# A change to a kernel

A Trainium2 kernel in Tile for eight cores. Each change is traced through the code before it is run; then its result is given, and at the end why.

## The inputs

From the reference program:

~~~python
kernel_name = 'mk_hybrid_d1_jaxref_r4_d764dd'
~~~

The reference program's inputs, by name, type and shape, before any split over the cores:

~~~text
L0_attn_a_x: bfloat16 [2, 2048, 256]
L0_attn_a_W_qkv: bfloat16 [256, 768]
L0_attn_a_b_qkv: bfloat16 [768]
L0_attn_a_ln_w: bfloat16 [256]
L0_attn_a_ln_b: bfloat16 [256]
L0_attn_b_W_q: bfloat16 [256, 256]
L0_attn_b_b_q: bfloat16 [256]
L0_attn_b_W_k: bfloat16 [256, 256]
L0_attn_b_b_k: bfloat16 [256]
L0_attn_b_W_v: bfloat16 [256, 256]
L0_attn_b_b_v: bfloat16 [256]
L0_attn_b_W_o: bfloat16 [256, 256]
L0_attn_b_b_o: bfloat16 [256]
L0_ffn_Wg: bfloat16 [256, 8]
L0_ffn_bg: bfloat16 [8]
L0_ffn_W1: bfloat16 [8, 256, 512]
L0_ffn_b1: bfloat16 [8, 512]
L0_ffn_W2: bfloat16 [8, 512, 256]
L0_ffn_b2: bfloat16 [8, 256]
~~~

## The kernel

This version passes the check below.

~~~python
import ml_dtypes
import numpy as np
import concourse.bass as bass
import concourse.tile as tile
from concourse import mybir
BF = mybir.dt.bfloat16
F32 = mybir.dt.float32
U32 = mybir.dt.uint32
ALU = mybir.AluOpType
ACTF = mybir.ActivationFunctionType
AX = mybir.AxisListType
T = 2048
D = 256
C = 256
E = 8
H = 512
def input_shard_spec():
    return {}
def _tables():
    a = np.arange(128)[:, None]
    b = np.arange(128)[None, :]
    band = ((b >= a - 64) & (b <= a - 1)).astype(np.float32) / 128.0
    tri = np.zeros((128, 128), np.float32)
    tri[:64, :64] = (b >= a)[:64, :64] / 128.0
    ident = np.eye(128, dtype=np.float32)
    blk = (a // 16 == b // 16).astype(np.float32)
    blk17 = np.repeat((a // 16 == np.arange(8)[None, :]).astype(np.float32), 17, axis=1)
    shared = np.concatenate([ident, band, tri, blk, blk17], axis=1).astype(ml_dtypes.bfloat16)
    first = band.copy()
    first[:64] = 0.0
    mask0 = np.stack([first] + [band] * 7)
    n = np.arange(8)[:, None] * C + np.arange(C)[None, :]
    dec = np.exp(-n.astype(np.float64) / T)
    decp = np.ascontiguousarray(dec.reshape(8, 2, 128).transpose(0, 2, 1)).astype(np.float32)
    decp = np.concatenate([decp, (1e-6 / decp.astype(np.float64)).astype(np.float32)], axis=2)
    iota = np.tile(np.arange(8, dtype=np.float32)[None, None, :], (8, 128, 1))
    mine = np.concatenate([decp, iota, mask0.astype(np.float32)], axis=2)
    return shared, np.ascontiguousarray(mine)
def kernel(tc, ins, outs):
    nc = tc.nc
    x = ins["L0_attn_a_x"]
    out = outs[0]
    shared_np, mine_np = _tables()
    shared_d = nc.inline_tensor(shared_np, name="c_shared")
    mine_d = nc.inline_tensor(mine_np, name="c_mine")
    from contextlib import ExitStack
    with ExitStack() as st:
        cp = st.enter_context(tc.sbuf_pool(name="const", bufs=1))
        wp = st.enter_context(tc.sbuf_pool(name="work", bufs=2))
        hp = st.enter_context(tc.sbuf_pool(name="hid", bufs=9))
        ps_h = st.enter_context(tc.psum_pool(name="psh", bufs=2))
        ps_o = st.enter_context(tc.psum_pool(name="pso", bufs=2))
        ps_m = st.enter_context(tc.psum_pool(name="psm", bufs=4))
        nc.scalar.preload_act_table_set("gelu_and_others")
        pid = nc.sync.partition_id()
        row0 = pid * C
        haloff = ((pid + 7) % 8) * C + 192
        xs = [cp.tile([128, 2, D], BF, name=f"xs{b}") for b in range(2)]
        halo = cp.tile([128, D], BF, name="halo")
        wqkv = cp.tile([128, 2, 768], BF, name="wqkv")
        shared = cp.tile([128, 648], BF, name="shared")
        mine = cp.tile([128, 140], F32, name="mine")
        dec, iota, mask0 = mine[:, 0:4], mine[:, 4:12], mine[:, 12:140]
        browa = cp.tile([6, 128], BF, name="browa")
        brow = cp.tile([34, 128], BF, name="brow")
        wg = cp.tile([128, 2, E], BF, name="wg")
        w1 = cp.tile([128, E, 2, H], BF, name="w1")
        w2 = cp.tile([128, E, 4, D], BF, name="w2")
        b2 = cp.tile([8, D], BF, name="b2")
        wraw = cp.tile([128, 4, 2, D], BF, name="wraw")
        bkr = cp.tile([1, D], BF, name="bkr")
        lnw = cp.tile([128, D], BF, name="lnw")
        lnb = cp.tile([128, D], BF, name="lnb")
        bva = cp.tile([1, D], BF, name="bva")
        bvb = cp.tile([128, D], BF, name="bvb")
        bob = cp.tile([128, D], BF, name="bob")
        bgb = cp.tile([128, E], BF, name="bgb")
        def bcast(name, n, lo=0):
            return ins[name][:].unsqueeze(0)[:, lo : lo + n].broadcast_to([128, n])
        nc.scalar.dma_start(out=shared[:], in_=shared_d[:, :])
        nc.scalar.dma_start(out=browa[0:6, :], in_=ins["L0_attn_a_b_qkv"].rearrange("(j p) -> j p", p=128))
        nc.scalar.dma_start(out=wqkv[:], in_=ins["L0_attn_a_W_qkv"].rearrange("(k p) n -> p k n", p=128))
        nc.scalar.dma_start(out=brow[0:32, :], in_=ins["L0_ffn_b1"].rearrange("e (j p) -> (e j) p", p=128))
        nc.scalar.dma_start(out=brow[32:34, :], in_=ins["L0_attn_b_b_q"].rearrange("(j p) -> j p", p=128))
        nc.gpsimd.dma_start(out=bva[:], in_=ins["L0_attn_a_b_qkv"][512:768].unsqueeze(0))
        nc.gpsimd.dma_start(out=lnb[:], in_=bcast("L0_attn_a_ln_b", D))
        nc.gpsimd.dma_start(out=lnw[:], in_=bcast("L0_attn_a_ln_w", D))
        for b in range(2):
            nc.sync.dma_start(
                out=xs[b][:], in_=x[b, bass.ds(row0, C), :].rearrange("(n p) d -> p n d", p=128)
            )
            nc.sync.dma_start(out=halo[64 * b : 64 * b + 64, :], in_=x[b, bass.ds(haloff, 64), :])
        nc.sync.dma_start(out=mine[:], in_=mine_d[bass.ds(pid, 1), :, :].rearrange("o p f -> p (o f)"))
        nc.sync.dma_start(out=wg[:], in_=ins["L0_ffn_Wg"].rearrange("(k p) e -> p k e", p=128))
        nc.sync.dma_start(out=bgb[:], in_=bcast("L0_ffn_bg", E))
        for e in range(0, E, 2):
            nc.sync.dma_start(
                out=w1[:, e : e + 2], in_=ins["L0_ffn_W1"][e : e + 2].rearrange("e (k p) h -> p e k h", p=128)
            )
            if e == 0:
                nc.sync.dma_start(out=b2[:], in_=ins["L0_ffn_b2"][:, :])
            nc.sync.dma_start(
                out=w2[:, e : e + 2], in_=ins["L0_ffn_W2"][e : e + 2].rearrange("e (k p) d -> p e k d", p=128)
            )
        nc.sync.dma_start(out=bvb[:], in_=bcast("L0_attn_b_b_v", D))
        nc.sync.dma_start(out=bob[:], in_=bcast("L0_attn_b_b_o", D))
        nc.sync.dma_start(out=bkr[:], in_=ins["L0_attn_b_b_k"][:].unsqueeze(0))
        for i, nm in enumerate("qkvo"):
            nc.sync.dma_start(
                out=wraw[:, i], in_=ins["L0_attn_b_W_" + nm].rearrange("(o p) c -> p o c", p=128)
            )
        ident = shared[:, 0:128]
        band = shared[:, 128:256]
        tri = shared[0:64, 256:320]
        blk = shared[:, 384:512]
        blk17 = shared[:, 512:648]
        ones = cp.tile([1, 128], BF, name="ones")
        nc.vector.memset(ones[:], 1.0)
        warm = cp.tile([128, 256], BF, name="warm")
        nc.vector.memset(warm[:], 0.0)
        sBs = [cp.tile([64, 128], BF, name=f"sB{i}") for i in range(2)]
        for sb in sBs:
            nc.gpsimd.memset(sb[:], 0.0)
        mhalf = cp.tile([128, 2], F32, name="mhalf")
        nc.vector.memset(mhalf[:], -0.5)
        bvd = cp.tile([128, 2, D], F32, name="bvd")
        def warm_up(n):
            pw = ps_h.tile([128, 256], F32, name="pwarm", tag="ph")
            for i in range(n):
                nc.tensor.matmul(pw[:], warm[:, 0:128], warm[:], start=True, stop=True)
        bqk = cp.tile([128, 6], F32, name="bqk")
        bcol = cp.tile([128, 34], F32, name="bcol")
        def bias_cols(dst, src, n):
            pt = ps_m.tile([128, n], BF, name="pt_b", tag="m")
            nc.tensor.transpose(pt[:], src[:], ident[0:n, 0:n])
            nc.vector.tensor_copy(dst[:], pt[:])
        wT = cp.tile([128, 4, 2, D], BF, name="wT")
        def weight_T():
            for i in range(4):
                pt = ps_m.tile([128, 2, D], BF, name="pt_w", tag="m")
                for k in range(2):
                    for o in range(2):
                        nc.tensor.transpose(
                            pt[:, k, 128 * o : 128 * o + 128], wraw[:, i, o, 128 * k : 128 * k + 128], ident
                        )
                nc.scalar.copy(wT[:, i], pt[:])
                yield
        def evac(eng, dst, src):
            if eng == "act":
                nc.scalar.copy(dst, src)
            else:
                nc.vector.tensor_copy(dst, src)
        def ln_stats(srcs, tag):
            n = len(srcs)
            mv = wp.tile([128, n, 2], F32, name="mv", tag="mv" + tag)
            rs = wp.tile([128, n], F32, name="rs", tag="rs" + tag)
            bs = wp.tile([128, n, 6], F32, name="bs", tag="bs" + tag)
            for i, s in enumerate(srcs):
                nc.vector.bn_stats(bs[:, i], s)
            for i in range(n):
                nc.vector.bn_aggr(mv[:, i], bs[:, i])
            nc.vector.tensor_scalar_add(rs[:], mv[:, :, 1], 1e-5)
            nc.gpsimd.tensor_tensor(rs[:], rs[:], mhalf[:, 0:n], ALU.pow)
            return mv, rs
        def normalize(dst, src, mv, rs, i):
            nc.vector.tensor_scalar(dst, src, mv[:, i, 0:1], rs[:, i : i + 1], ALU.subtract, ALU.mult)
        xnT = cp.tile([128, 2, 2, 320], BF, name="xnT")
        def halo_ln():
            mv, rs = ln_stats([halo[:]], "h")
            yield
            hn = wp.tile([128, D], BF, name="hn")
            normalize(hn[:], halo[:], mv, rs, 0)
            yield
            pt = ps_m.tile([128, 2, 128], BF, name="pt_h", tag="m")
            for k in range(2):
                nc.tensor.transpose(pt[:, k], hn[:, 128 * k : 128 * k + 128], ident)
            nc.scalar.copy(xnT[:, :, :, 0:64], pt[:].rearrange("p k (b t) -> p k b t", b=2))
            yield
        def transpose2(tile, dst, eng):
            if eng == "both":
                pts = [ps_m.tile([128, 2, 128], BF, name="pt_x", tag="m") for k in range(2)]
                for n in range(2):
                    for k in range(2):
                        nc.tensor.transpose(pts[k][:, n], tile(n, k), ident)
                nc.vector.tensor_copy(dst[:, 0], pts[0][:].rearrange("p n t -> p (n t)"))
                nc.scalar.copy(dst[:, 1], pts[1][:].rearrange("p n t -> p (n t)"))
            else:
                pt = ps_m.tile([128, 2, 2, 128], BF, name="pt_x", tag="m")
                for n in range(2):
                    for k in range(2):
                        nc.tensor.transpose(pt[:, k, n], tile(n, k), ident)
                evac(eng, dst, pt[:].rearrange("p k n t -> p k (n t)"))
        def ln_T(srcs, dst, tag, eng):
            mv, rs = ln_stats(srcs, tag)
            yield
            xns = []
            for n in range(2):
                xn = wp.tile([128, D], BF, name="xn", tag=f"xn{n}{tag}")
                normalize(xn[:], srcs[n], mv, rs, n)
                xns.append(xn)
            yield
            transpose2(lambda n, k: xns[n][:, 128 * k : 128 * k + 128], dst, eng)
            yield
        x1 = [cp.tile([128, 2, D], F32, name=f"x1_{b}") for b in range(2)]
        def attn_a(b, eng):
            yield from ln_T(
                [xs[b][:, n] for n in range(2)], xnT[:, :, b, 64:320], "a", "both" if b == 0 else "act"
            )
            qT = wp.tile([128, 2, C], BF, name="qT")
            kT = wp.tile([128, 2, 320], BF, name="kT")
            for j in range(2):
                pq = ps_m.tile([128, C], F32, name="pq", tag="m")
                for k in range(2):
                    nc.tensor.matmul(
                        pq[:], wqkv[:, k, 128 * j : 128 * j + 128], xnT[:, k, b, 64:320],
                        start=(k == 0), stop=(k == 1),
                    )
                nc.scalar.activation(qT[:, j], pq[:], ACTF.Identity, bias=bqk[:, j : j + 1])
                pk = ps_m.tile([128, 320], F32, name="pk", tag="m")
                for k in range(2):
                    nc.tensor.matmul(
                        pk[:], wqkv[:, k, 256 + 128 * j : 384 + 128 * j], xnT[:, k, b, :],
                        start=(k == 0), stop=(k == 1),
                    )
                if eng == "act":
                    nc.scalar.activation(kT[:, j], pk[:], ACTF.Identity, bias=bqk[:, 2 + j : 3 + j])
                else:
                    nc.vector.tensor_scalar_add(kT[:, j], pk[:], bqk[:, 2 + j : 3 + j])
            yield
            v = wp.tile([128, 3, D], BF, name="v")
            for n in range(3):
                m = 128 if n < 2 else 64
                pv = ps_m.tile([128, D], F32, name="pv", tag="m")
                for k in range(2):
                    nc.tensor.matmul(
                        pv[0:m], xnT[:, k, b, 128 * n : 128 * n + m], wqkv[:, k, 512:768],
                        start=(k == 0), stop=False,
                    )
                nc.tensor.matmul(pv[0:m], ones[:, 0:m], bva[:], start=False, stop=True)
                nc.scalar.copy(v[0:m, n], pv[0:m])
            yield
            xlb = wp.tile([128, 2, D], F32, name="xlb")
            for n in range(2):
                nc.gpsimd.tensor_tensor(xlb[:, n], xs[b][:, n], lnb[:], ALU.add)
            sAs = []
            for n in range(2):
                sc = ps_m.tile([128, 192], F32, name="sc", tag="m")
                for k in range(2):
                    nc.tensor.matmul(
                        sc[:, 0:128], kT[:, k, 128 * n : 128 * n + 128], qT[:, k, 128 * n : 128 * n + 128],
                        start=(k == 0), stop=(k == 1),
                    )
                for k in range(2):
                    nc.tensor.matmul(
                        sc[0:64, 128:192], kT[:, k, 128 * n + 128 : 128 * n + 192],
                        qT[:, k, 128 * n + 64 : 128 * n + 128], start=(k == 0), stop=(k == 1),
                    )
                sA = wp.tile([128, 128], BF, name="sA", tag=f"sA{n}")
                sAs.append(sA)
                nc.vector.tensor_tensor(sA[:], sc[:, 0:128], mask0 if n == 0 else band, ALU.mult)
                nc.vector.tensor_tensor(sBs[n][:, 64:128], sc[0:64, 128:192], tri, ALU.mult)
            yield
            pos = []
            for n in range(2):
                po = ps_m.tile([128, D], F32, name="po", tag="m")
                nc.tensor.matmul(po[:], sAs[n][:], v[:, n], start=True, stop=False)
                nc.tensor.matmul(po[:], sBs[n][:], v[0:64, n + 1], start=False, stop=True)
                pos.append(po)
            yield
            mv, rs = ln_stats([po[:] for po in pos], "o")
            ts = []
            for n in range(2):
                t = wp.tile([128, D], F32, name="t_o", tag=f"t_o{n}")
                nc.vector.scalar_tensor_tensor(t[:], pos[n][:], mv[:, n, 0:1], lnw[:], ALU.subtract, ALU.mult)
                ts.append(t)
            yield
            for n in range(2):
                nc.vector.scalar_tensor_tensor(
                    x1[b][:, n], ts[n][:], rs[:, n : n + 1], xlb[:, n], ALU.mult, ALU.add
                )
            yield
        class Ffn:
            def __init__(self, src, dst):
                self.src, self.dst, self.h, self.open = src, dst, {}, []
                self.xT = wp.tile([128, 2, C], BF, name="xT")
                self.G = wp.tile([128, 2, 8], F32, name="G")
                self.acc = wp.tile([128, 2, D], F32, name="acc")
            def pre(self, eng):
                xT, G = self.xT, self.G
                yield from ln_T(self.src, xT[:], "f", eng)
                pl = ps_m.tile([128, 2, 8], F32, name="pl", tag="m")
                for n in range(2):
                    for k in range(2):
                        nc.tensor.matmul(
                            pl[:, n], xT[:, k, 128 * n : 128 * n + 128], wg[:, k], start=(k == 0), stop=(k == 1)
                        )
                lg = wp.tile([128, 2, 8], F32, name="lg")
                nc.vector.tensor_tensor(lg[:], pl[:], bgb[:].unsqueeze(1).broadcast_to([128, 2, 8]), ALU.add)
                top = wp.tile([128, 2, 8], F32, name="top")
                idx = wp.tile([128, 2, 8], U32, name="idx")
                d = wp.tile([128, 2, 8], F32, name="d")
                for n in range(2):
                    nc.vector.max(top[:, n], lg[:, n])
                nc.vector.tensor_tensor(d[:], top[:], top[:, :, 0:1].broadcast_to([128, 2, 8]), ALU.subtract)
                th = wp.tile([128, 2, 8], F32, name="th")
                nc.scalar.activation(th[:], d[:], ACTF.Tanh, scale=0.1)
                for n in range(2):
                    nc.vector.max_index(idx[:, n], top[:, n], lg[:, n])
                idf = wp.tile([128, 2, 2], F32, name="idf")
                nc.vector.tensor_copy(idf[:], idx[:, :, 0:2])
                yield
                eq = wp.tile([128, 2, 2, 8], F32, name="eq")
                nc.vector.tensor_tensor(
                    eq[:], iota.unsqueeze(1).unsqueeze(1).broadcast_to([128, 2, 2, 8]),
                    idf[:].unsqueeze(3).broadcast_to([128, 2, 2, 8]), ALU.is_equal,
                )
                ex = wp.tile([128, 2, 8], F32, name="ex")
                nc.vector.tensor_scalar(ex[:], th[:], -1.0, 1.0, ALU.mult, ALU.add)
                nc.vector.reciprocal(ex[:], ex[:])
                nc.vector.tensor_scalar(ex[:], ex[:], 2.0, -1.0, ALU.mult, ALU.add)
                z = wp.tile([128, 2], F32, name="z")
                nc.vector.reduce_sum(z[:], ex[:], axis=AX.X)
                den = wp.tile([128, 2], F32, name="den")
                nc.vector.scalar_tensor_tensor(den[:], z[:], 1e-9, ex[:, :, 1], ALU.mult, ALU.add)
                nc.vector.tensor_scalar_add(den[:], den[:], 1.0)
                g = wp.tile([128, 2, 2], F32, name="g")
                nc.vector.reciprocal(g[:, :, 0], den[:])
                nc.vector.tensor_tensor(g[:, :, 1], g[:, :, 0], ex[:, :, 1], ALU.mult)
                yield
                Gb = wp.tile([128, 2, 8], BF, name="Gb")
                nc.vector.tensor_tensor(
                    eq[:], eq[:], g[:].unsqueeze(3).broadcast_to([128, 2, 2, 8]), ALU.mult
                )
                nc.vector.tensor_tensor(G[:], eq[:, :, 0], eq[:, :, 1], ALU.add)
                nc.gpsimd.tensor_copy(Gb[:], G[:])
                self.Gb = Gb
                yield
            def bias2(self, ns=(0, 1)):
                pg = ps_m.tile([8, 2, 128], BF, name="pg", tag="m")
                for n in range(2):
                    nc.tensor.transpose(pg[:, n], self.Gb[:, n], ident)
                gT = wp.tile([8, 2, 128], BF, name="gT")
                nc.vector.tensor_copy(gT[:], pg[:])
                yield
                pb = ps_m.tile([128, 2, D], F32, name="pb", tag="m")
                lo, hi = ns[0], ns[-1] + 1
                for n in ns:
                    nc.tensor.matmul(pb[:, n], gT[:, n], b2[:], start=True, stop=True)
                nc.vector.tensor_tensor(self.acc[:, lo:hi], self.acc[:, lo:hi], pb[:, lo:hi], ALU.add)
                yield
            def layer1(self, e, jps=(0, 1)):
                if 0 in jps:
                    self.h[e] = hp.tile([128, 4, C], BF, name="hT")
                hT = self.h[e]
                for jp in jps:
                    ph = ps_h.tile([128, 2, C], F32, name="ph", tag="ph")
                    for j in range(2):
                        hb = 2 * jp + j
                        for k in range(2):
                            nc.tensor.matmul(
                                ph[:, j], w1[:, e, k, 128 * hb : 128 * hb + 128], self.xT[:, k],
                                start=(k == 0), stop=(k == 1),
                            )
                    for j in range(2):
                        hb = 2 * jp + j
                        nc.scalar.activation(
                            hT[:, hb], ph[:, j], ACTF.Gelu, bias=bcol[:, 4 * e + hb : 4 * e + hb + 1]
                        )
            def layer2(self, e, ns=(0, 1), close=True):
                hT = self.h[e]
                if not self.open:
                    self.po = ps_o.tile([128, 2, D], F32, name="po2", tag="o")
                for n in ns:
                    for hb in range(4):
                        nc.tensor.matmul(
                            self.po[:, n], hT[:, hb, 128 * n : 128 * n + 128], w2[:, e, hb],
                            start=(hb == 0), stop=(hb == 3),
                        )
                    self.open.append(n)
                if not close:
                    return
                for n in self.open:
                    o = self.dst[n] if e == E - 1 else self.acc[:, n]
                    a = self.src[n] if e == 0 else self.acc[:, n]
                    nc.vector.scalar_tensor_tensor(
                        o, self.po[:, n], self.G[:, n, e : e + 1], a, ALU.mult, ALU.add
                    )
                self.open = []
        x2 = [cp.tile([128, 2, D], F32, name=f"x2_{b}") for b in range(2)]
        x3 = [cp.tile([128, 2, D], F32, name=f"x3_{b}") for b in range(2)]
        x2b = [cp.tile([128, 2, D], F32, name=f"x2b_{b}") for b in range(2)]
        yo = [cp.tile([128, n * D], BF, name=f"yo_{i}") for i, n in enumerate((2, 1, 1))]
        every = [cp.tile([128, 8, n * D], BF, name=f"every{i}") for i, n in enumerate((2, 1, 1))]
        comp = [cp.tile([128, 2, 17], F32, name=f"comp{b}") for b in range(2)]
        kvall = [cp.tile([128, 8, 34], F32, name=f"kvall{b}") for b in range(2)]
        def attn_b(b, gather):
            xT = wp.tile([128, 2, C], BF, name="xTb")
            yield from ln_T([x2[b][:, n] for n in range(2)], xT[:], "b", "both")
            for n in range(2):
                nc.gpsimd.tensor_tensor(x2b[b][:, n], x2[b][:, n], bob[:], ALU.add)
            vv = wp.tile([128, 2, 2, 129], BF, name="vv")
            for g in range(2):
                nc.gpsimd.tensor_copy(vv[:, :, g, 128:129], dec[:, 0:2].unsqueeze(2))
            kf = wp.tile([128, 2, D], BF, name="kf")
            for n in range(2):
                pkv = ps_m.tile([128, 2, D], F32, name="pkv", tag="m")
                for k in range(2):
                    nc.tensor.matmul(
                        pkv[:, 0], xT[:, k, 128 * n : 128 * n + 128], wT[:, 1, k, :], start=(k == 0), stop=False
                    )
                nc.tensor.matmul(pkv[:, 0], ones[:], bkr[:], start=False, stop=True)
                for k in range(2):
                    nc.tensor.matmul(
                        pkv[:, 1], xT[:, k, 128 * n : 128 * n + 128], wT[:, 2, k, :], start=(k == 0), stop=(k == 1)
                    )
                nc.scalar.activation(kf[:, n], pkv[:, 0], ACTF.Relu)
                nc.vector.scalar_tensor_tensor(
                    vv[:, n, :, 0:128], pkv[:, 1].rearrange("p (g f) -> p g f", g=2), dec[:, n : n + 1],
                    bvd[:, n].rearrange("p (g f) -> p g f", g=2), ALU.mult, ALU.add,
                )
            yield
            pkk = ps_m.tile([128, 2, 129], F32, name="pkk", tag="m")
            for g in range(2):
                for n in range(2):
                    nc.tensor.matmul(
                        pkk[:, g], kf[:, n, 128 * g : 128 * g + 128], vv[:, n, g], start=(n == 0), stop=(n == 1)
                    )
            tm = wp.tile([128, 2, 128], F32, name="tm")
            nc.vector.tensor_tensor(
                tm[:], pkk[:, :, 0:128], blk.unsqueeze(1).broadcast_to([128, 2, 128]), ALU.mult
            )
            nc.vector.tensor_copy(comp[b][:, :, 16:17], pkk[:, :, 128:129])
            nc.vector.reduce_sum(
                comp[b][:, :, 0:16], tm[:].rearrange("p g (h e) -> p g e h", e=16), axis=AX.X
            )
            gather(b, kvall[b][:], comp[b][:].rearrange("p g e -> p (g e)"))
            yield
            qf = wp.tile([128, 2, C], BF, name="qf")
            for j in range(2):
                pq = ps_m.tile([128, C], F32, name="pqb", tag="m")
                for k in range(2):
                    nc.tensor.matmul(
                        pq[:], wT[:, 0, k, 128 * j : 128 * j + 128], xT[:, k], start=(k == 0), stop=(k == 1)
                    )
                nc.scalar.activation(qf[:, j], pq[:], ACTF.Relu, bias=bcol[:, 32 + j : 33 + j])
            yield
            kv = wp.tile([128, 2, 17], F32, name="kv")
            nc.vector.reduce_sum(
                kv[:].rearrange("p g e -> p (g e)"), kvall[b][:].rearrange("p r f -> p f r"), axis=AX.X
            )
            kvb = wp.tile([128, 2, 136], BF, name="kvb")
            nc.vector.tensor_tensor(
                kvb[:].rearrange("p g (h e) -> p g h e", e=17),
                blk17.rearrange("p (h e) -> p h e", e=17).unsqueeze(1).broadcast_to([128, 2, 8, 17]),
                kv[:].unsqueeze(2).broadcast_to([128, 2, 8, 17]), ALU.mult,
            )
            yield
            obs = []
            for n in range(2):
                pn = ps_m.tile([128, 2, 8, 17], F32, name="pn", tag="m")
                for g in range(2):
                    nc.tensor.matmul(
                        pn[:, g], qf[:, g, 128 * n : 128 * n + 128],
                        kvb[:, g].rearrange("p (h e) -> p h e", e=17), start=True, stop=True,
                    )
                rd = wp.tile([128, 2, 8], F32, name="rd", tag=f"rd{n}")
                nc.vector.tensor_scalar_add(rd[:], pn[:, :, :, 16], dec[:, 2 + n : 3 + n])
                obs.append((pn, rd))
            for n, (pn, rd) in enumerate(obs):
                nc.vector.reciprocal(rd[:], rd[:])
            for n, (pn, rd) in enumerate(obs):
                ob = wp.tile([128, 2, 8, 16], BF, name="ob", tag=f"ob{n}")
                nc.vector.tensor_tensor(
                    ob[:], pn[:, :, :, 0:16], rd[:].unsqueeze(3).broadcast_to([128, 2, 8, 16]), ALU.mult
                )
                obs[n] = ob
            yield
            oT = wp.tile([128, 2, C], BF, name="oT")
            transpose2(lambda n, g: obs[n][:, g].rearrange("p h e -> p (h e)"), oT, "both")
            yield
            for n in range(2):
                po = ps_m.tile([128, D], F32, name="pw", tag="m")
                for g in range(2):
                    nc.tensor.matmul(
                        po[:], oT[:, g, 128 * n : 128 * n + 128], wT[:, 3, g, :], start=(g == 0), stop=(g == 1)
                    )
                nc.vector.tensor_tensor(x3[b][:, n], x2b[b][:, n], po[:], ALU.add)
            yield
        def pair(t):
            return [t[:, n] for n in range(2)]
        def single(fn):
            fn()
            yield
        def bvd_gen():
            for n in range(2):
                nc.gpsimd.tensor_scalar(bvd[:, n], bvb[:], dec[:, n : n + 1], None, ALU.mult)
            yield
        ET = mybir.EngineType
        with tc.collective(
            replica_groups=[list(range(8))],
            shared_outs=[kvall[0][:], kvall[1][:], every[0][:], every[1][:], every[2][:]],
            sems=5,
        ) as cc, tc.manual_schedule(engines={ET.PE, ET.Activation, ET.DVE, ET.Pool}):
            sems = cc.sems
            def gather(i, dst, src):
                inc = cc.remote_dma_broadcast_einops(dst, src, remote_sem=sems[i], repeat="R p f -> S p R f")
                cc.wait_inc(sems[i], inc, acquire=[dst])
            def ship(i):
                gather(2 + i, every[i][:], yo[i][:])
                if i == 0:
                    nc.sync.dma_start(
                        out=out[0].rearrange("(r n p) d -> p r n d", r=8, p=128),
                        in_=every[0][:].rearrange("p r (n d) -> p r n d", n=2),
                    )
                else:
                    nc.sync.dma_start(
                        out=out[1].rearrange("(r n p) d -> p r n d", r=8, p=128)[:, :, i - 1], in_=every[i][:]
                    )
            yo0 = yo[0][:].rearrange("p (n d) -> p n d", n=2)
            f = [
                Ffn(pair(x1[0]), pair(x2[0])),
                Ffn(pair(x1[1]), pair(x2[1])),
            ]
            a0, a1, hl = attn_a(0, "dve"), attn_a(1, "act"), halo_ln()
            p = [f[0].pre("both"), f[1].pre("act")]
            w, bd = weight_T(), bvd_gen()
            bb = [attn_b(0, gather), attn_b(1, gather)]
            def go(*gs):
                for g in gs:
                    next(g, None)
            warm_up(36)
            go(a0, hl, a0, hl)
            bias_cols(bqk, browa, 6)
            go(a0, hl, a1)
            go(a0, a0, a0, a1, a1, a0, a0)
            warm_up(4)
            bias_cols(bcol, brow, 34)
            go(a1)
            warm_up(4)
            go(a0, p[0])
            go(a1)
            warm_up(10)
            go(p[0], p[0])
            side = {}
            def at(i, q, *gs):
                side.setdefault((i, q), []).extend(gs)
            def bias(fi):
                yield from f[fi].bias2((0,) if fi == 3 else (0, 1))
            def pre(fi):
                f.append(Ffn(pair(x3[fi - 2]), pair(yo0) if fi == 2 else [yo[1][:], yo[2][:]]))
                yield from f[fi].pre("both")
            for fi in range(4):
                g = bias(fi)
                at(8 * fi + 3, 0, g)
                at(8 * fi + 4, 0, g)
            at(0, 0, p[0])
            at(0, 1, p[0], a1)
            at(1, 0, p[0])
            at(1, 1, a1)
            at(1, 3, a1)
            at(2, 1, a1, bd)
            at(2, 3, p[1])
            at(3, 2, p[1])
            at(3, 3, p[1])
            at(4, 1, w)
            at(4, 2, p[1])
            at(4, 3, p[1])
            at(5, 1, w)
            at(5, 2, p[1])
            at(6, 0, w)
            at(6, 3, w)
            for j in range(2):
                i0 = 8 * (j + 1)
                d = (0, 2)[j]
                b = bb[j]
                def rel(r, *gs):
                    at(i0 + 1 + (r - d) // 4, (r - d) % 4, *gs)
                at(i0, 3, b)
                if j == 0:
                    rel(2, b)
                else:
                    at(i0, 1, b)
                for r in (3, 6, 8, 9, 13, 15, 18, 20):
                    rel(r, b)
                p.append(pre(2 + j))
                rel(20, p[2 + j])
                rel(25, p[2 + j])
                rel(27, p[2 + j])
                i0 += 8
                at(i0, 0, p[2 + j])
                at(i0 + 1, 0, p[2 + j])
                at(i0 + 1, 1, p[2 + j])
            for i in range(32):
                fi, e = divmod(i, 8)
                if e == 0 and fi >= 2:
                    f[fi - 1].layer2(E - 1)
                    go(*side.get((i, 3), []))
                    if fi == 3:
                        ship(0)
                    for q in range(2):
                        f[fi].layer1(0, (q,))
                        go(*side.get((i, q), []))
                    continue
                for q in range(4):
                    if q < 2:
                        f[fi].layer1(e, (q,))
                    elif i:
                        fp, ep = divmod(i - 1, 8)
                        if fp < 3 or q == 2:
                            f[fp].layer2(ep, (q - 2,), close=(fp == 3 or q == 3))
                    go(*side.get((i, q), []))
            f[3].layer2(E - 1, (0,))
            ship(1)
            last = f[3].bias2((1,))
            for e in range(E):
                f[3].layer2(e, (1,))
                if e in (1, 2):
                    go(last)
            ship(2)
~~~

## The check

Each version is built for the chip and then run in the instruction-level simulator with its race detector on. The run must end, and the outputs must be finite and agree with the reference within bounds. A version can fail by a data race, a semaphore race, a deadlock, NaN or inf, wrong values, a read of memory that it has not written, or a refusal by the build. The simulator fills memory that was never written with NaN and refuses most reads of bytes that still belong to an earlier tile. Tile gives a tile its slot at its first write; tiles of one tag take their slots in the order in which the code first writes them, while other ready work may be reordered; a deadlock over slots is found when the kernel is built.

## Change 1, to the kernel above

~~~diff
--- before.py
+++ after.py
@@ -152,11 +152,13 @@
                 nc.vector.tensor_copy(dst, src)
         def ln_stats(srcs, tag):
             n = len(srcs)
-            mv = wp.tile([128, n, 2], F32, name="mv", tag="mv" + tag)
-            rs = wp.tile([128, n], F32, name="rs", tag="rs" + tag)
             bs = wp.tile([128, n, 6], F32, name="bs", tag="bs" + tag)
             for i, s in enumerate(srcs):
                 nc.vector.bn_stats(bs[:, i], s)
+            return ln_close(bs, n, tag)
+        def ln_close(bs, n, tag):
+            mv = wp.tile([128, n, 2], F32, name="mv", tag="mv" + tag)
+            rs = wp.tile([128, n], F32, name="rs", tag="rs" + tag)
             for i in range(n):
                 nc.vector.bn_aggr(mv[:, i], bs[:, i])
             nc.vector.tensor_scalar_add(rs[:], mv[:, :, 1], 1e-5)
@@ -190,8 +192,13 @@
                     for k in range(2):
                         nc.tensor.transpose(pt[:, k, n], tile(n, k), ident)
                 evac(eng, dst, pt[:].rearrange("p k n t -> p k (n t)"))
-        def ln_T(srcs, dst, tag, eng):
-            mv, rs = ln_stats(srcs, tag)
+        def ln_T(srcs, dst, tag, eng, split=False):
+            bs = wp.tile([128, 2, 6], F32, name="bs", tag="bs" + tag)
+            nc.vector.bn_stats(bs[:, 0], srcs[0])
+            if split:
+                yield
+            nc.vector.bn_stats(bs[:, 1], srcs[1])
+            mv, rs = ln_close(bs, 2, tag)
             yield
             xns = []
             for n in range(2):
@@ -302,13 +309,13 @@
                 for n in range(2):
                     nc.vector.max(top[:, n], lg[:, n])
                 nc.vector.tensor_tensor(d[:], top[:], top[:, :, 0:1].broadcast_to([128, 2, 8]), ALU.subtract)
-                th = wp.tile([128, 2, 8], F32, name="th")
-                nc.scalar.activation(th[:], d[:], ACTF.Tanh, scale=0.1)
                 for n in range(2):
                     nc.vector.max_index(idx[:, n], top[:, n], lg[:, n])
                 idf = wp.tile([128, 2, 2], F32, name="idf")
                 nc.vector.tensor_copy(idf[:], idx[:, :, 0:2])
                 yield
+                th = wp.tile([128, 2, 8], F32, name="th")
+                nc.scalar.activation(th[:], d[:], ACTF.Tanh, scale=0.1)
                 eq = wp.tile([128, 2, 2, 8], F32, name="eq")
                 nc.vector.tensor_tensor(
                     eq[:], iota.unsqueeze(1).unsqueeze(1).broadcast_to([128, 2, 2, 8]),
@@ -395,7 +402,7 @@
         kvall = [cp.tile([128, 8, 34], F32, name=f"kvall{b}") for b in range(2)]
         def attn_b(b, gather):
             xT = wp.tile([128, 2, C], BF, name="xTb")
-            yield from ln_T([x2[b][:, n] for n in range(2)], xT[:], "b", "both")
+            yield from ln_T([x2[b][:, n] for n in range(2)], xT[:], "b", "both", split=True)
             for n in range(2):
                 nc.gpsimd.tensor_tensor(x2b[b][:, n], x2[b][:, n], bob[:], ALU.add)
             vv = wp.tile([128, 2, 2, 129], BF, name="vv")
@@ -532,14 +539,12 @@
             go(a0, hl, a0, hl)
             bias_cols(bqk, browa, 6)
             go(a0, hl, a1)
-            go(a0, a0, a0, a1, a1, a0, a0)
-            warm_up(4)
+            go(a0, a0, a0, a1, a0, a1, a0)
             bias_cols(bcol, brow, 34)
             go(a1)
             warm_up(4)
             go(a0, p[0])
-            go(a1)
-            warm_up(10)
+            warm_up(4)
             go(p[0], p[0])
             side = {}
             def at(i, q, *gs):
@@ -558,16 +563,17 @@
             at(1, 0, p[0])
             at(1, 1, a1)
             at(1, 3, a1)
-            at(2, 1, a1, bd)
-            at(2, 3, p[1])
-            at(3, 2, p[1])
+            at(2, 1, a1)
+            at(2, 3, a1, bd)
+            at(3, 1, p[1])
             at(3, 3, p[1])
-            at(4, 1, w)
-            at(4, 2, p[1])
-            at(4, 3, p[1])
-            at(5, 1, w)
-            at(5, 2, p[1])
+            at(4, 1, p[1])
+            at(4, 3, w)
+            at(5, 1, p[1])
+            at(5, 2, w)
+            at(5, 3, p[1])
             at(6, 0, w)
+            at(6, 1, p[1])
             at(6, 3, w)
             for j in range(2):
                 i0 = 8 * (j + 1)
@@ -575,12 +581,13 @@
                 b = bb[j]
                 def rel(r, *gs):
                     at(i0 + 1 + (r - d) // 4, (r - d) % 4, *gs)
+                at(i0, 2, b)
                 at(i0, 3, b)
                 if j == 0:
                     rel(2, b)
                 else:
                     at(i0, 1, b)
-                for r in (3, 6, 8, 9, 13, 15, 18, 20):
+                for r in (4, 6, 9, 10, 14, 15, 18, 20):
                     rel(r, b)
                 p.append(pre(2 + j))
                 rel(20, p[2 + j])
@@ -588,13 +595,14 @@
                 rel(27, p[2 + j])
                 i0 += 8
                 at(i0, 0, p[2 + j])
-                at(i0 + 1, 0, p[2 + j])
-                at(i0 + 1, 1, p[2 + j])
+                at(i0 + 1, 1 - j, p[2 + j])
+                at(i0 + 1, 2 - j, p[2 + j])
             for i in range(32):
                 fi, e = divmod(i, 8)
                 if e == 0 and fi >= 2:
-                    f[fi - 1].layer2(E - 1)
-                    go(*side.get((i, 3), []))
+                    for n in range(2):
+                        f[fi - 1].layer2(E - 1, (n,))
+                        go(*side.get((i, 2 + n), []))
                     if fi == 3:
                         ship(0)
                     for q in range(2):
@@ -607,7 +615,7 @@
                     elif i:
                         fp, ep = divmod(i - 1, 8)
                         if fp < 3 or q == 2:
-                            f[fp].layer2(ep, (q - 2,), close=(fp == 3 or q == 3))
+                            f[fp].layer2(ep, (q - 2,), close=(fp == 3 or q == 3 or ep == E - 1))
                     go(*side.get((i, q), []))
             f[3].layer2(E - 1, (0,))
             ship(1)
~~~

### Trace

1. Hunks in order.
(a) `ln_stats` allocates and fills `bs`, then calls the new `ln_close(bs, n, tag)`, which allocates `mv`, `rs` (tags "mv"/"rs"+tag).
(b) `ln_T` gets `split`. It allocates `bs` itself and may yield between the two `bn_stats`.
(c) `pre`: `th` and its Tanh move past the fourth yield.
(d) `attn_b` passes `split=True`.
(e) Prologue: a0/a1 reordered, `go(a1)` dropped, warm-ups cut (tag "ph").
(f) Side table: a1, bd, p[1], w moved.
(g) Side table for b: `at(i0, 2, b)` added, the `rel` list changed, p[2+j] slots become `1 - j`, `2 - j`.
(h) At i = 16, 24 `layer2(E-1)` is called per n, with side slots (i,2) and (i,3).
(i) `close` gains `or ep == E - 1` (pso slots).

2. Hunks (a) and (b). The shape is [128, 2, 6] for n = 2 as before, and the tag is still "bs"+tag. `ln_close` reads `bs[:, 0]` and `bs[:, 1]`; in `ln_T` both are written before the call. Callers of `ln_stats` remain "h" (n = 1) and "o" (n = 2), and both fill all n entries. Tags a, o, b, f are each held by at most two live users with bufs=2. Is `mhalf[:, 0:n]` still in range? n is at most 2 and `mhalf` has 2 columns. Closed.

3. Hunk (c). `d` is written before the yield and read after it. Could another `pre` overwrite it between? p[0], p[1], p[2], p[3] run in disjoint periods (steps 7, 11 and 12), so no other `pre` comes between, and `d` survives. `th` is written by `nc.scalar.activation(th[:], d[:], ...)`, and its only reader, `nc.vector.tensor_scalar(ex[:], th[:], ...)`, comes later in the same step. Closed.

4. Hunk (e), where step numbers count `next` calls. attn_a has 9: stats, normalize, transpose, q/k, v, scores, po, t, x1. `go(a0, hl, a0, hl)` gives a0=2, hl=2. `bias_cols(bqk...)` follows. `go(a0, hl, a1)` gives a0=3, hl=3, a1=1. The long go runs a0 4,5,6, a1 2, a0 7, a1 3, a0 8. Then `go(a1)` gives a1=4, and `go(a0, p[0])` gives a0=9 (x1[0] complete) and p0=1. `go(p[0], p[0])` gives p0=3.
a0 step 4 reads `bqk` and the halo columns of `xnT`, and both are already written. a1 step 4 reads its own `xnT` columns from a1 step 3 and the same halo. `bcol` is written before any layer1.

5. PSUM slots, tag "m", bufs=4. Does a1 step 3 between a0 steps 7 and 8 wedge the PE queue? a0 step 7 holds two `po`. a1 step 3 takes the "act" path and needs one `pt_x`, making three. Next is a0 step 8, which reads both `pos` for the last time. `pt_b` could be a fourth, and a1 step 4's `pq` comes after the release. No allocation needs a tile whose last reader stands later in the code. The removed `warm_up` calls write `pwarm`, which nothing reads, so no data goes with them.

6. Hunk (f), a1. (0,1) step 5; (1,1) step 6; (1,3) step 7; (2,1) step 8; (2,3) step 9. That totals 9. `pos` lives from (1,3) to (2,1), and side slot (2,0) is empty, so no "m" tile is requested between. The shared single buffers `sBs[n]` are written by a1 at step 6, and their a0 reader is a0 step 7, long before in the code. x1[1] is complete at (2,3). p1 starts at (3,1). bd runs at (2,3), and its first reader is attn_b, from i = 10.

7. The `pre` generators have 6 steps: three from `ln_T`, then idf, g, Gb. p0: 4 at (0,0), 5 at (0,1), 6 at (1,0). Layer1(0) reads xT from step 3, and the first G reader is the close at (1, q=3), which is later. p1: (3,1), (3,3), (4,1), (5,1), (5,3), (6,1) gives six, all before i = 8. w needs four: (4,3), (5,2), (6,0), (6,3), all before attn_b reads `wT`.

8. attn_b now has 11 steps: four in `ln_T`, then kf/vv, gather, qf, kvb, ob, oT, x3. Does the table supply eleven? For j=0, d=0: (8,2), (8,3), (9,2), then r = 4,6,9,10,14,15,18,20 gives (10,0), (10,2), (11,1), (11,2), (12,2), (12,3), (13,2), (14,0). Eleven. For j=1, i0=16, d=2: (16,2), (16,3), (16,1), then (17,2), (18,0), (18,3), (19,0), (20,0), (20,1), (21,0), (21,2). Eleven. At i = 16 slots 2 and 3 are run before 0 and 1, so the order holds.
`gather` falls at step 6 and its reader `reduce_sum(kv...)` at step 8, behind `cc.wait_inc(..., acquire=[dst])`. The gathers keep their order 0, 1, then the ships.

9. Is x2 ready for the first half-statistics? At i = 8 (fi=1, the ordinary path), q=2 gives fp=0, ep=7. `close` is true through `ep == E - 1`, so `self.dst[0]`, that is x2[0][:,0], is written before side (8,2) reads `srcs[0]`. At q=3 n=1 is closed, and then (8,3) reads `srcs[1]`. At i = 16 `layer2(E - 1, (n,))` uses the default close=True, and side slot `2 + n` follows. Each half is written before it is read.

10. Hunks (h) and (i), pso. After a close `self.open = []`, so n=1 draws a fresh `po2` of 2×256×4 = 2048 bytes, one bank. Only `po[:, 1]` of it is written, and only that is read, since the loop is over `self.open`. Could the half-closed tile collide with the next matmuls? The other slot is a different bank, and returning to the first slot waits for its DVE reader, which is earlier in the code. At ordinary e with fp < 3, q=2 leaves n=0 open and q=3 closes both, as before. The final layer `a` is `self.acc[:, n]`, closed for both n at e=6.

11. p2: rel 20, 25, 27 are (14,0), (15,1), (15,3); then (16,0), (17,1), (17,2). x3[0] finishes at (14,0), with b listed before p[2]. xT is ready at (15,3), ahead of layer1 at 16. G arrives only at (17,2): does the first close read it too early? At i=17, q=2, fp=2, ep=0, so close is false and the DVE reads nothing. Then side (17,2) writes `G`, and q=3 closes and reads it. It closes by one slot.

12. p3: (21,2), (22,3), (23,1), then (24,0), and with j=1 (25,0), (25,1). Here fp=3 closes already at q=2 of i=25, and G is written at (25,1), before that. Using `1 - j` matters here and is right. x3[1] finishes at (21,2), before p3's first step in the same slot. `f.append` for f[3] comes at (21,2), after f[2] at (14,0), so the indices hold.

13. Bias steps: f[1] at (11,0), (12,0) follow its first acc write at (9,3). f[2] at (19,0), (20,0) follow (17,3), and Gb is written at (17,2). f[3]'s Gb is ready at (25,1), before (27,0). At i = 24 both halves of yo[0] are closed before `ship(0)`, and slots (24,2) and (24,3) are empty.

14. Weighing. Every generator receives its full number of steps, and every moved read stands after its write in program order. PSUM and work slots never need a tile still to be read later. The riskiest access is f[2]'s first combine reading `G` in i=17. It is closed by `close=(fp == 3 or q == 3 or ep == E - 1)` being false at q=2, with p2's last step in side (17,2). The half-wise x2 read is closed by the new `ep == E - 1` term at i = 8 and by the calls `layer2(E - 1, (n,))` at i = 16. Arithmetic is unchanged. The forecast is a pass.

Verdict before the run: it passes the check (chance of passing: 93 in 100).

### Result

The version passed the check.

## Why change 1 passed

A near version read memory that it had not written, or went out of bounds:

~~~text
concourse.bass_interp.WorkerFailure: Worker process crashed during simulation: 1 (exit code 1), 2 (exit code 1), 3 (exit code 1), 4 (exit code 1), 5 (exit code 1), 6 (exit code 1), 7 (exit code 1), 8 (exit code 1)
Worker 1 raised RuntimeError: Attempt to read data for sbuf tensor G_1452 (id: 210) accessed memory that's potentially conflicting with
- G_208 (line 293, id: 58)
(The other workers' errors are in this exception's `raised`, and on stderr.)
~~~

From that version to this one:

~~~diff
--- before.py
+++ after.py
@@ -596,6 +596,6 @@
                 i0 += 8
                 at(i0, 0, p[2 + j])
-                at(i0 + 1, 1, p[2 + j])
-                at(i0 + 1, 2, p[2 + j])
+                at(i0 + 1, 1 - j, p[2 + j])
+                at(i0 + 1, 2 - j, p[2 + j])
             for i in range(32):
                 fi, e = divmod(i, 8)
~~~

The deciding place is the gate tile of `f[3]`. In `layer2` the combine reads `self.G[:, n, e : e + 1]`, and for `fp == 3` the condition `close=(fp == 3 or q == 3 or ep == E - 1)` is already true at i = 25, q = 2. The sixth step of `pre`, which writes `G`, must therefore stand earlier. With j = 1 and i0 = 24, `at(i0 + 1, 1 - j, ...)` and `at(i0 + 1, 2 - j, ...)` put the fifth and sixth steps at (25,0) and (25,1), ahead of that combine. For j = 0 they fall at (17,1) and (17,2). There `fp` is 2, so the combine waits until q = 3.

The near version used 1 and 2 for both values of j. Its p[3] wrote `G` in side slot (25,2), after the q = 2 combine in program order. That combine read a tile with no earlier write, whose bytes still belonged to an earlier `G`: the message names `G_1452` against `G_208`. These are likely the tile of `f[3]` and, with bufs=2, that of `f[1]`; the message does not say which `Ffn` each belongs to.

The deciding rule is in the message and the stated check: most reads need the tile's own write before them in program order, and this combine's read of `G` is one of them. Tile cannot order a read after a write that the code places later.

On a chip. No chip run of this version is shown, and a pass in the simulator leaves that open.

The trace in hindsight. The forecast was right. Step 12 decided it: `f[3]` closes at q = 2 of i = 25, and `G` is written at (25,1), so "Using `1 - j` matters here and is right". The near version's failure confirms exactly that margin. Recounting gives 9 steps for `attn_a`, 11 for each `attn_b` and 6 for each `pre`, as stated. Step 14 put the combine of `f[2]` at i = 17 first among the risks; it has a margin of one slot too, but the near version left its slots (17,1) and (17,2) as they are here and broke at `f[3]`. The result settles the doubts about the half-wise x2 read and the single-half pso tiles for the simulator only.

To carry over. When generator steps are moved in a hand-written interleaving, compute for every instance the slot of the last producing step and of the first consumer, especially where one instance, here `fp == 3`, consumes earlier than the others.
